# A change to a kernel

A Trainium2 kernel in Tile. Each change is traced through the code before it is run; then its result is given, and at the end why.

## The inputs

From the reference program:

~~~python
kernel_name = 'mk_macaron_d4_jaxref_r8_278f67'
~~~

The reference program's inputs, by name, type and shape:

~~~text
L0_attn_x: float32 [1, 2048, 128]
L0_attn_Wq: float32 [128, 1024]
L0_attn_Wk: float32 [128, 256]
L0_attn_Wv: float32 [128, 256]
L0_attn_Wconv: float32 [1536, 4]
L0_attn_Wa: float32 [128, 16]
L0_attn_Walpha: float32 [128, 16]
L0_attn_Wb: float32 [128, 4]
L0_attn_A_log: float32 [16]
L0_attn_dt_bias: float32 [16]
L0_attn_norm_w: float32 [64]
L0_attn_Wo: float32 [1024, 128]
L0_ffn_router_w: float32 [8, 128]
L0_ffn_router_b: float32 [8]
L0_ffn_expert_w: float32 [8, 128, 128]
L0_ffn_expert_b: float32 [8, 128]
L1_attn_W_in: float32 [128, 384]
L1_attn_b_in: float32 [384]
L1_attn_W_out: float32 [128, 128]
L1_attn_b_out: float32 [128]
L1_ffn_rw1: float32 [128, 128]
L1_ffn_rb1: float32 [128]
L1_ffn_rw2: float32 [128, 8]
L1_ffn_rb2: float32 [8]
L1_ffn_we1: float32 [8, 128, 512]
L1_ffn_be1: float32 [8, 512]
L1_ffn_we2: float32 [8, 512, 128]
L1_ffn_be2: float32 [8, 128]
L2_attn_guidance_trajectories: float32 [64, 128]
L2_ffn_router_gate: float32 [8, 128]
L2_ffn_w_gate: float32 [8, 512, 128]
L2_ffn_router_up: float32 [8, 128]
L2_ffn_w_up: float32 [8, 512, 128]
L2_ffn_router_down: float32 [8, 512]
L2_ffn_w_down: float32 [8, 128, 512]
L3_attn_a: float32 [128]
L3_attn_b: float32 [128]
L3_attn_w_out: float32 [128, 128]
L3_attn_b_out: float32 [128]
L3_ffn_router_w: float32 [128, 16]
L3_ffn_wg_r: float32 [16, 128, 32]
L3_ffn_wu_r: float32 [16, 128, 32]
L3_ffn_wd_r: float32 [16, 32, 128]
L3_ffn_wg_s: float32 [2, 128, 64]
L3_ffn_wu_s: float32 [2, 128, 64]
L3_ffn_wd_s: float32 [2, 64, 128]
~~~

## The kernel

This version passes the check below. Parts that the changes do not touch are left out, as marked.

~~~python
from contextlib import ExitStack
import numpy as np
import concourse.bass as bass
import concourse.tile as tile
from concourse import bass_utils, mybir
from concourse._compat import with_exitstack
F32 = mybir.dt.float32
BF16 = mybir.dt.bfloat16
AF = mybir.ActivationFunctionType
ALU = mybir.AluOpType
AX = mybir.AxisListType
PSUM = bass.MemoryType.PSUM
DRAM = bass.MemoryType.DRAM
P = 128
T = 2048
NT = T // P
BLK = 512
NB = T // BLK
# ... lines 19 to 22 left out
class Net:
    def __init__(self, ctx, tc, ins):
        self.tc, self.nc, self.ins = tc, tc.nc, ins
        nc = self.nc
        self.cpool = ctx.enter_context(tc.tile_pool(name="const", bufs=1))
        self.x = self.keep("x", [P, T])
        for b in range(NB):
            nc.sync.dma_start(self.x[:, blk(b)], ins["xT"][:, blk(b)])
        c = self.load("c128", [P, C_END])
        self.vec = self.load("vec", [P, V_END])
        self.row = self.keep("row", [P, R_END])
        nc.sync.dma_start(self.row, ins["row"].partition_broadcast(P))
        self.ident = c[:, C_ID : C_ID + P]
        self.upto = c[:, C_M : C_M + P]
        self.band = c[:, C_PT : C_PT + 3 * P].rearrange("p (k s) -> p k s", k=3)
        self.sela = c[:, C_SA : C_SA + 64].rearrange("p (i r) -> p i r", i=2)
        self.rev = {8: c[:, C_R8 : C_R8 + 8], 16: c[:, C_R16 : C_R16 + 16]}
        self.ident_bf = self.half("ident_bf", self.ident)
        with self.tc.tile_pool(name="sel", bufs=1) as pool:
            for name in ("sel8", "sel16"):
                sel = self.load(name, list(_SHAPES[name]), pool, tag="sel")
                setattr(self, name, self.half(f"{name}_bf", sel, P))
        self.avg = self.keep("avg", [P, P])
        nc.vector.memset(self.avg, 1.0 / P)
        self.center = self.keep("center", [P, P])
        self.quarter = self.keep("quarter", [P, 4, P])
        nc.gpsimd.memset(self.quarter, 0.0)
        for i in range(4):
            nc.gpsimd.memset(self.quarter[32 * i : 32 * i + 1, i, :], 1.0)
        nc.vector.tensor_tensor(self.center, self.ident, self.avg, ALU.subtract)
        self.eps = self.keep("eps", [P, 2])
        nc.vector.memset(self.eps[:, 0:1], 1e-5)
        nc.vector.memset(self.eps[:, 1:2], 1e-6)
    def keep(self, name, shape):
        return self.cpool.tile(shape, F32, tag=name, name=name)
    def half(self, name, src, rows=None, pool=None):
# ... lines 59 to 64 left out
    def load(self, name, shape, pool=None, tag=None):
        t = (pool or self.cpool).tile(shape, F32, tag=tag or name, name=name)
        self.nc.sync.dma_start(t, self.ins[name])
        return t
    def col(self, at):
        return self.vec[:, at : at + 1]
    def layernorm(self, pool):
        nc, tc = self.nc, self.tc
        xn = pool.tile([P, T], F32, tag="xn", name="xn")
        with tc.tile_pool(name="ln_s", bufs=2) as sp, tc.tile_pool(
# ... lines 75 to 96 left out
    def norm(self, sp, bank, b, xn=None, temp=None, wait=1):
# ... lines 98 to 129 left out
    def first_of_max(self, sp, l, E, k, oh=None):
# ... lines 131 to 143 left out
    def weights(self, sp, l, E, mode):
# ... lines 145 to 152 left out
        if mode != "top1":
# ... lines 154 to 156 left out
            _, oh2 = self.first_of_max(sp, l2, E, 2)
# ... lines 158 to 177 left out
    def rows_in_parts(self, sp, bank, cmb, rows):
# ... lines 179 to 193 left out
        ct = rows(3 * n, BF16)
# ... lines 195 to 197 left out
    def rows_stored(self, bank, cmb, ct, dp):
# ... lines 199 to 205 left out
        d = dp.tile([16, BLK], F32, tag="ct", name="rt_cd", bufs=4)[0:n]
# ... lines 207 to 209 left out
    def logits(self, sp, bank, src, w, E, bias=None):
# ... lines 211 to 218 left out
        if bias is None:
# ... lines 220 to 240 left out
        except StopIteration as end:
            return end.value
def blk(b):
    return slice(b * BLK, (b + 1) * BLK)
def tok(b, i):
    return slice(b * BLK + i * P, b * BLK + (i + 1) * P)
# ... lines 247 to 254 stand in the diff
        self.kp = ctx.enter_context(net.tc.tile_pool(name="f_r", bufs=1))
        self.dp = ctx.enter_context(net.tc.tile_pool(name="f_d", bufs=1, space=DRAM))
        self.kept, self.turn = {}, {}
    def rows(self, n, dtype):
        if n not in self.kept:
            count = 2 if dtype == BF16 else 1
            self.kept[n] = [
                self.kp.tile([P, BLK], dtype, tag=f"ct{n}{k}", name=f"f_ct{n}{k}") for k in range(count)
            ]
            for t in self.kept[n]:
                self.net.nc.gpsimd.memset(t, 0.0)
            self.turn[n] = 0
        self.turn[n] += 1
        return self.kept[n][self.turn[n] % len(self.kept[n])]
    def temp(self, name):
        return self.sp.tile([P, BLK], F32, tag="t", name=name, bufs=self.temps)
    def work(self, name):
        if not self.works:
            return self.temp(name)
        return self.sp.tile([P, BLK], F32, tag="j", name=name, bufs=self.works)
# ... lines 275 to 281 stand in the diff
        return self.pp.tile([P, BLK], F32, tag="y", name=name, bufs=1)
    def bank(self, name):
        return self.pp.tile([P, BLK], F32, tag="sm", name=name, bufs=self.small)
    def bank2(self, name):
        return self.pp.tile([P, 2 * BLK], BF16, tag="sm", name=name, bufs=self.small)
    def norm(self, b, xn=None, temp=None, wait=1):
        return self.net.norm(self.sp, self.bank, b, xn, temp, wait)
    def logits(self, src, w, E, bias=None):
        return self.net.logits(self.sp, self.bank, src, w, E, bias)
    def router(self, l, E, mode, rows=None):
        cmb = yield from self.net.weights(self.sp, l, E, mode)
        return (yield from self.net.rows_in_parts(self.sp, self.bank2, cmb, rows or self.rows))
    def stored(self, l, E, mode):
        cmb = yield from self.net.weights(self.sp, l, E, mode)
        return (yield from self.net.rows_stored(self.bank, cmb, self.work("f_cf"), self.dp))
    def fetch(self, place, d, first):
        rows = d[first : first + 4].rearrange("e t -> (e t)")
        self.net.nc.sync.dma_start(place.rearrange("p e t -> p (e t)"), rows.partition_broadcast(P))
        return place
    def spread(self, sel, ct):
        cb = self.pp.tile([P, BLK], F32, tag="cb", name="cb", bufs=4 - self.small)
        self.net.nc.tensor.matmul(cb, lhsT=sel, rhs=ct, start=True, stop=True)
        return cb
    def run(self, steps):
        steps[0].head()
        for step, after in zip(steps, steps[1:] + [None]):
            if after is not None:
                after.head()
            step.body()
class Step:
    def __init__(self, head, body):
        made = []
        self.head = lambda: made.append(whole(head()))
        self.body = lambda: whole(body(made[0]))
class Weave:
    def __init__(self, slack, beside):
        self.slack, self.beside = slack, beside
        self.clock, self.active, self.waiting = 0, [], []
        self.done, self.made, self.late = set(), {}, None
        self.requests = []
    def job(self, name, after, parts, slack=None):
        self.waiting.append((name, set(after), parts, slack))
    def request(self, name, after, may, bring):
        self.requests.append((name, after, may, bring))
    def start(self, name, parts, slack):
        self.active.append([self.clock, name, parts(), slack])
    def step(self, job):
        try:
            job[0] = self.clock + next(job[2]) + (self.slack if job[3] is None else job[3])
        except StopIteration as end:
            self.made[job[1]] = end.value
            self.done.add(job[1])
            self.active.remove(job)
    def pump(self):
        for each in list(self.waiting):
            count = sum(job[3] is None for job in self.active)
            if each[1] <= self.done and (each[3] is not None or count < self.beside):
                self.waiting.remove(each)
                self.start(each[0], *each[2:])
        for job in list(self.active):
            if self.clock >= job[0]:
                self.step(job)
        while self.requests and self.requests[0][1] in self.done and self.requests[0][2]():
            name, _, _, bring = self.requests.pop(0)
            bring()
            self.done.add(name)
    def finish(self, needs):
        while not needs <= self.done:
            mine = [job for job in self.active if job[1] in needs]
            if mine:
                self.step(mine[0])
                continue
            mine = [each for each in self.waiting if each[0] in needs]
# ... lines 355 to 357 left out
            elif self.late is not None:
# ... lines 359 to 367 left out
    def end_late(self):
        (name, parts), self.late = self.late, None
        whole(parts)
        self.done.add(name)
    def run(self, bodies):
        for name, needs, body in bodies:
            if self.late is not None and self.late[0][0] != name[0]:
                self.end_late()
            self.finish(set(needs))
            parts, count = body(), 0
            for more in parts:
                self.clock += 1
                count += 1
                if more == "late":
                    self.late = name, parts
                    break
                if count == 2 and self.late is not None:
                    self.end_late()
                self.pump()
            else:
                self.done.add(name)
        if self.late is not None:
            self.end_late()
# ... lines 391 to 409 left out
def gated_attention(net, w):
    nc, tc = net.nc, net.tc
    with ExitStack() as ctx:
        kp = ctx.enter_context(tc.tile_pool(name="ga_k", bufs=1))
        xn = net.layernorm(kp)
        pp = ctx.enter_context(tc.tile_pool(name="ga_p", bufs=2, space=PSUM))
        def half(name, src, rows=None):
            return net.half(f"ga_{name}", src, rows, kp)
        with tc.tile_pool(name="ga_c", bufs=1) as cp:
# ... lines 419 to 422 left out
        sp = ctx.enter_context(tc.tile_pool(name="ga_s", bufs=2))
# ... lines 424 to 435 left out
        for each in diags:
            for d in each:
                nc.gpsimd.memset(d.rearrange("p b c d -> p (b c d)"), 0.0)
        def temp(name):
# ... lines 440 to 442 left out
        def rows_of(parts, n, name):
# ... lines 444 to 447 left out
        def small(tag, n):
# ... lines 449 to 522 left out
        def prepare(b, out):
# ... lines 524 to 553 left out
            rows = sp.tile([12, BLK], BF16, tag="krows", name="ga_krows", bufs=1)
# ... lines 555 to 572 left out
        def chunk(b, i, p, made):
# ... lines 574 to 623 left out
            if not last:
# ... lines 625 to 642 left out
                st = state[:, p]
# ... lines 644 to 703 left out
        def output(b, made):
# ... lines 705 to 753 left out
        for _ in prepare(0, made[0]):
            pass
        for b in range(NB):
# ... lines 757 to 760 left out
            active = []
            while todo or active:
                if todo and len(active) < 4:
                    active.append(todo.pop(0))
                active = [s for s in active if next(s, active) is not active]
                next(beside, None)
                next(beside, None)
            for _ in beside:
                pass
        for _ in output(NB - 1, made[NB - 1]):
            pass
def moe_silu(net, fl, w):
    nc = net.nc
    def routed(xn, router):
        r_ps = fl.bank("f1_r_ps")
        nc.tensor.matmul(r_ps, lhsT=w["rw1"], rhs=xn, start=True, stop=True)
        r1 = fl.work("f1_r1")
# ... lines 778 to 780 left out
        l = yield from fl.logits(src, w["rw2"], 8, net.row[:, R_RB2 : R_RB2 + 8])
        return (yield from router(l, 8, "top2"))
    def body(b, xn, weights):
# ... lines 784 to 807 left out
        spread, biases = weights()
# ... lines 809 to 822 left out
        t = fl.temp("f1_t")
# ... lines 824 to 826 left out
def silu_steps(net, fl, w, more):
    routed, products = moe_silu(net, fl, w)
    def head(b):
        xn = yield from fl.norm(b)
        return xn, (yield from routed(xn, fl.router))
    def body(b, made):
        xn, ct = made
        spread = lambda e: fl.spread(net.sel8[:, e, :], ct)
        beside = more.get(b, iter(()))
        for _ in products(b, xn, lambda: (spread, lambda y: net.biases(y, w["be2"], ct, True))):
            next(beside, None)
            yield
        for _ in beside:
            pass
    return [Step(lambda b=b: head(b), lambda made, b=b: body(b, made)) for b in range(NB)]
class Slots:
    HT, TILES = 2 * BLK // P, 2 * 2 * BLK // P + 7
    def __init__(self, net, w, ctx):
        nc, tc = net.nc, net.tc
        self.net, self.w = net, w
        kp = self.kp = ctx.enter_context(tc.tile_pool(name="s_k", bufs=1))
        dp = self.dp = ctx.enter_context(tc.tile_pool(name="s_d", bufs=1, space=DRAM))
        keep = lambda name, shape, dtype=F32: kp.tile(shape, dtype, tag=name, name=f"s_{name}")
        n, m = self.HT, self.TILES
        w["be2f"] = keep("be2f", [8, P])
        nc.sync.dma_start(w["be2f"], net.ins["be2"][0:8])
        self.run = keep("run", [P, 8, n])
        nc.vector.memset(self.run, 1.0)
        nc.vector.memset(self.run[:, :, 0:1], 0.0)
        one = keep("one", [P, 24])
        nc.vector.memset(one, 1.0)
        self.one = one
        self.number = keep("number", [P, 24])
        nc.vector.tensor_tensor_scan(self.number, one, one, -1.0, ALU.mult, ALU.add)
        self.full = keep("full", [P, 8])
        nc.vector.tensor_scalar(self.full, self.number[:, 0:8], float(P), None, ALU.mult)
        self.oh = [keep(f"oh{k}", [P, 2, n, 8]) for k in range(2)]
        self.cmb = [keep(f"cmb{k}", [P, n, 8]) for k in range(2)]
        self.share = [keep(f"share{k}", [P, 2, n]) for k in range(2)]
# ... lines 866 to 871 stand in the diff
            nc.sync.dma_start(
                d.rearrange("(s r) d -> s (r d)", s=m).rearrange("s (k c) -> s k c", c=BLK),
                zeros.unsqueeze(1).to_broadcast([m, P * P // BLK, BLK]),
            )
        self.rows_of = {}
    def route(self, b, sp, bank, temp, held):
        nc, net, w = self.net.nc, self.net, self.w
        k, at = b // 2, slice(4 * (b % 2), 4 * (b % 2) + 4)
        xn = yield from net.norm(sp, bank, b, temp("s_xn"), temp, 3)
# ... lines 881 to 884 left out
        r = temp("s_r")
# ... lines 886 to 889 left out
        xt = self.rows_of[b] = held("s_xt")
# ... lines 891 to 893 left out
        l = yield from net.logits(sp, bank, src, w["rw2"], 8, net.row[:, R_RB2 : R_RB2 + 8])
# ... lines 895 to 898 left out
        mx, _ = net.first_of_max(sp, l, 8, 1, oh1)
# ... lines 900 to 921 left out
    def sort(self, k, bank, temp):
        nc, net, n = self.net.nc, self.net, self.HT
        oh = self.oh[k]
        space = temp("s_sort")
        m, total, before = (space[:, i * n * 8 : (i + 1) * n * 8] for i in range(3))
# ... lines 927 to 930 left out
        tiles = lambda a: a.rearrange("p (t e) -> p t e", e=8)
# ... lines 932 to 940 left out
        nc.vector.tensor_tensor_scan(
            before, self.run.rearrange("p e t -> p (e t)"), total, 0.0, ALU.mult, ALU.add
# ... lines 943 to 963 left out
        slot = self.slot[k]
        nc.vector.tensor_copy(slot, place.rearrange("p j t -> p (j t)"))
        for t in range(n):
            rows = self.rows_of[2 * k + t // 4][:, t % 4 * P : (t % 4 + 1) * P]
            for j in range(2):
                at = slot[:, j * n + t : j * n + t + 1]
                nc.gpsimd.indirect_dma_start(self.xd[k], bass.IndirectOffsetOnAxis(at, 0), rows, None)
# ... lines 971 to 979 left out
    def load(self, k, fl):
        nc = self.net.nc
        places = [fl.mid("s_x") for _ in range(2)]
        places = [p[:, i, :] for p in places for i in range(4)]
        for at, tiles in zip(places, self.groups()):
            n = len(tiles) * P
            nc.sync.dma_start(
                at[:, 0:n].rearrange("p (s d) -> p s d", d=P),
                self.xd[k][tiles[0] * P : tiles[0] * P + n].rearrange("(s p) d -> p s d", p=P),
            )
        return places
        yield
    def body(self, k, behind):
        nc, net, fl, w = self.net.nc, self.net, behind.fl, self.w
        if k == 0:
            behind.free -= 3
            self.wide = [fl.wide("s_w") for _ in range(3)]
        xs = behind.weave.made["loaded", 0, k]
        groups = self.groups()
        weights = lambda s: self.wide[s // 2 % 2][:, s % 2 * 2 : s % 2 * 2 + 2, :].rearrange("p a b -> p (a b)")
        biases, turned, sums = {}, {}, {}
        def fetch(s):
# ... lines 1002 to 1005 left out
            nc.vector.tensor_copy(weights(s), src)
# ... lines 1007 to 1009 left out
        def turn(g):
# ... lines 1011 to 1016 left out
            turned[g] = fl.temp("s_xf")
            nc.scalar.copy(turned[g][:, 0:n], ps[:, 0:n])
        def first(s):
            ps = fl.h("s_h_ps")
            x = turned[s // 4][:, s % 4 * P : (s % 4 + 1) * P]
            for c in range(4):
                at = slice(c * P, (c + 1) * P)
                nc.tensor.matmul(ps[:, at], lhsT=weights(s)[:, at], rhs=x, start=True, stop=True)
# ... lines 1025 to 1028 left out
        def second(s):
# ... lines 1030 to 1034 left out
            for c in range(4):
                at = slice(c * P, (c + 1) * P)
                nc.tensor.matmul(
                    y, lhsT=h[:, at], rhs=weights(s)[:, 512 + c * P : 512 + (c + 1) * P], start=c == 0, stop=c == 3
                )
            if s == groups[g][-1]:
                n = len(groups[g]) * P
                ys = fl.temp("s_ys")
# ... lines 1043 to 1060 left out
        if k:
            behind.free += 3
    def combine(self, b, fl):
        nc, net, n = self.net.nc, self.net, self.HT
        k, first = b // 2, 4 * (b % 2)
        got = [fl.work(f"s_g{j}") for j in range(2)]
# ... lines 1067 to 1075 left out
        ct = fl.work("s_ct")[0:8]
# ... lines 1077 to 1089 left out
        yield 2
        xb = net.x[:, blk(b)]
        nc.vector.tensor_tensor(xb, ps, xb, ALU.add)
        yield 1
class FullAttention:
    K, KS = 72, 75
    BETWEEN = 16
# ... lines 1097 to 1103 stand in the diff
        self.qd = [dp.tile([4, 3, 32, BLK], BF16, name=f"fa_qd{b}") for b in range(NB)]
        self.kd = [dp.tile([3, P, BLK], BF16, name=f"fa_kd{b}") for b in range(NB)]
        self.dd = slots.dp.tile([NB, 16, BLK], F32, tag="dd", name="fa_dd")
        self.dr = slots.dp.tile([NB, 16, BLK], F32, tag="dr", name="fa_dr")
        self.one = kp.tile([3, BLK], BF16, tag="one", name="fa_one")
        nc.gpsimd.memset(self.one, 1.0)
        self.zero = kp.tile([3, BLK], BF16, tag="zero", name="fa_zero")
        nc.gpsimd.memset(self.zero, 0.0)
        w.update(Weights(net, kp, ["wqk", "wv1"]))
        o = kp.tile([P, NB - 1, BLK], F32, tag="o", name="fa_o")
        self.heads_of = [o[:, b, :] for b in range(NB - 1)]
        self.heads_of.append(slots.kp.tile([P, BLK], F32, tag="o3", name="fa_o3"))
        self.xn = kp.tile([P, T], F32, tag="xn", name="fa_xn")
        self.stacks, self.values_of, self.shifted, self.max_of = {}, {}, {}, {}
        self.late, self.late_max = [], None
        self.tiles = self.first_pass()
    def narrow(self, name):
        return self.pp.tile([P, BLK], F32, tag=self.tag, name=name, bufs=self.banks)
    def project(self, b, bank, sp, temp):
        nc, net, w = self.net.nc, self.net, self.w
# ... lines 1124 to 1127 left out
        def split(f, name):
            parts = sp.tile([P, 3, BLK], BF16, tag="fa_parts", name=name)
            split3(nc, parts, f, temp("fa_f_r"))
# ... lines 1131 to 1135 left out
        f = temp("fa_f")
# ... lines 1137 to 1144 left out
        f = temp("fa_f")
# ... lines 1146 to 1152 left out
    def in_front(self, fl):
        self.pp, self.tag, self.banks = fl.pp, "sm", 2
        self.first_values = self.values(0)
        def all_of(b):
            yield from self.project(b, fl.h, fl.sp, fl.temp)
            next(self.first_values)
            yield
        def beside():
            yield from fl.norm(2, self.xn[:, blk(2)])
            yield from all_of(2)
            for _ in range(48):
                next(self.tiles)
                yield
        steps = [
            Step(lambda b=b: fl.norm(b, self.xn[:, blk(b)]), lambda _, b=b: all_of(b)) for b in range(2)
        ]
        return steps, beside()
    def load_keys(self, g, b):
        nc = self.net.nc
        if b == 0:
            ks = self.ep.tile([self.KS, NB, 4, BLK], BF16, tag="ks", name="fa_ks")
            self.stacks[g] = ks
            nc.sync.dma_start(
                ks[self.K : self.KS].rearrange("p b h t -> p (b h) t"),
                self.one.unsqueeze(1).to_broadcast([3, 4 * NB, BLK]),
            )
        ks = self.stacks[g]
        for j in range(3):
            rows = self.kd[b][j, 32 * g : 32 * g + 32].rearrange("(f h) t -> f (h t)", h=4)
            nc.sync.dma_start(
                ks[24 * j : 24 * j + 24, b].rearrange("p h t -> p (h t)"),
                rows.unsqueeze(0).to_broadcast([3, 8, 4 * BLK]),
            )
    def load_queries(self, g, b):
        nc, K = self.net.nc, self.K
        qs = self.ep.tile([self.KS, 4, BLK], BF16, tag="qs", name="fa_qs", bufs=5)
        self.shifted[g, b] = qs
        rows = self.qd[b][g].rearrange("i (f h) t -> (i f) (h t)", h=4)
        nc.sync.dma_start(
            qs[0:K].rearrange("p h t -> p (h t)"), rows.unsqueeze(0).to_broadcast([3, 24, 4 * BLK])
        )
        nc.sync.dma_start(qs[K : self.KS], self.zero.unsqueeze(1).to_broadcast([3, 4, BLK]))
    def values(self, g):
        nc, net = self.net.nc, self.net
        v = self.ep.tile([P, NT, P], F32, tag="v", name="fa_v")
        self.values_of[g] = v
        for b in range(NB):
            ps = self.narrow("fa_v_ps").rearrange("p (i c) -> p i c", i=4)
            for i in range(4):
                nc.tensor.matmul(
                    ps[:, i, :],
                    lhsT=self.xn[:, tok(b, i)],
                    rhs=self.w["wv1"][:, g, :],
                    start=True,
                    stop=True,
                )
            bv = net.row[:, R_BV + g * P : R_BV + (g + 1) * P]
            nc.vector.tensor_tensor(
                v[:, 4 * b : 4 * b + 4, :], ps, bv.unsqueeze(1).to_broadcast([P, 4, P]), ALU.add
            )
            yield
    def tile(self, u, k):
        nc = self.net.nc
        g, b = self.units[u]
        if k == 0:
            self.max_of[u] = self.ep.tile([P, 4, 4, NB], F32, tag="mx", name="fa_mx", bufs=3)
        mx, qs, ks = self.max_of[u], self.shifted[g, b], self.stacks[g]
        c, h, i = k // 16, k // 4 % 4, k % 4
        s1 = self.narrow("fa_s1")
        nc.tensor.matmul(
            s1, lhsT=qs[:, h, i * P : (i + 1) * P], rhs=ks[:, c, h, :], start=True, stop=True
        )
        nc.vector.tensor_reduce(mx[:, h, i, c : c + 1], s1, AX.X, ALU.max)
        if k == 63:
            nm = self.ep.tile([P, 16], F32, tag="nm", name="fa_nm")
            nc.vector.tensor_reduce(
                nm, self.max_of.pop(u).rearrange("p h i c -> p (h i) c"), AX.X, ALU.max, negate=True
            )
            self.late_max = self.shift(qs, nm)
    def shift(self, qs, nm):
        nc, K = self.net.nc, self.K
        ps = self.narrow("fa_m_ps")[0:16, 0:P]
# ... lines 1235 to 1243 left out
    def first_pass(self):
        units, split = self.units, self.BETWEEN
        order = [(0, k) for k in range(48)] + [(1, k) for k in range(split)]
        order += [(0, k) for k in range(48, 64)] + [(1, k) for k in range(split, 64)]
        order += [(u, k) for u in range(2, len(units)) for k in range(64)]
        since, more = 0, iter(())
        for u, k in order:
            self.tile(u, k)
            since += 1
            if k == 63:
# ... lines 1254 to 1267 stand in the diff
            yield
        for _ in self.late_max:
            pass
    def weighted(self, g, b):
        nc = self.net.nc
        ks, qs, v = self.stacks[g], self.shifted.pop((g, b)), self.values_of[g]
# ... lines 1274 to 1280 left out
        for n in range(NT):
            exs = []
            for half in range(2):
# ... lines 1284 to 1296 left out
                exs.append(ex)
            yield 1
            self.flush()
            self.late.append(lambda n=n, exs=exs: sums(n, exs))
        def gather():
            avs = self.temp("fa_avs")
# ... lines 1303 to 1308 left out
        self.late.append(gather)
    def flush(self):
        for each in self.late:
            each()
        self.late.clear()
    def temp(self, name):
        return self.sp.tile([P, BLK], F32, tag="t", name=name, bufs=4)
    def output(self, b, sp, bank, temp):
        nc, net = self.net.nc, self.net
# ... lines 1318 to 1329 stand in the diff
        nc.tensor.matmul(y, lhsT=self.w["wout1"], rhs=den, start=True, stop=True)
        yield 2
        xb = net.x[:, blk(b)]
        nc.vector.scalar_tensor_tensor(xb, y, net.col(V_BO), xb, ALU.add, ALU.add)
        yield 1
    def run(self):
        tc = self.net.tc
        with ExitStack() as ctx:
            self.sp = ctx.enter_context(tc.tile_pool(name="fa_s", bufs=2))
            self.pp = ctx.enter_context(tc.tile_pool(name="fa_p", bufs=1, space=PSUM))
            self.tag, self.banks = "n", 3
            with tc.manual_schedule(engines={mybir.EngineType.PE, mybir.EngineType.DVE}):
                def last_block():
                    b = NB - 1
                    yield from self.net.norm(self.sp, self.narrow, b, self.xn[:, blk(b)])
                    yield from self.project(b, self.narrow, self.sp, self.temp)
                for tiles in last_block():
                    for _ in range(tiles):
                        next(self.tiles)
                next(self.first_values)
                while self.late_max is None:
# ... lines 1351 to 1386 stand in the diff
        self.last = kp.tile([P, 1], F32, tag="last", name="g_last")
        self.before = kp.tile([P, P + 1], F32, tag="before", name="g_before")
        self.scanned = kp.tile([P, 1], F32, tag="scanned", name="ss_last")
        self.mids, self.halves, self.weighed = {}, {}, {}
        self.free = 4
        self.places = None
    def constants(self):
        nc, net, gt = self.net.nc, self.net, self.w["gt"]
        gsq = self.fl.work("g_gsq")[0:64, 0:P]
# ... lines 1396 to 1409 left out
    def norm(self, b, xn=None):
        fl = self.fl
        if xn is None:
            xn = fl.sp.tile([P, BLK], F32, tag="xn", name="ln_xn", bufs=3)
        return fl.norm(b, xn, fl.work, 3)
    def run(self):
        fl = self.fl
        weave = self.weave = Weave(2, 2)
        order = [("slots", 0, k) for k in range(2)]
# ... lines 1419 to 1422 left out
        order += [("glu", 0, 0), ("down", 1, 3)] + [("glu", 0, b) for b in range(1, NB)]
        order += [("glu", 1, b) for b in range(NB)]
        self.in_slots(weave)
# ... lines 1426 to 1429 left out
        keep = [each for each in order if each[0] not in ("down", "slots") and each[:2] != ("glu", 1)]
        bodies = []
        for b in range(NB):
            norm = lambda b=b: self.norm(b, self.fl.work("ln_xt"))
            weave.job(("scanned", 0, b), [("glu", 0, b)], norm)
            after = [("scanned", 0, b), "constants"] + ([("scan", 0, b - 1)] if b else [])
            weave.job(("scan", 0, b), after, lambda b=b: self.scan(b))
        for name in order:
            kind, k, b = name
            after = keep[: max(keep.index(name) - 2, 0)][-1:] if name in keep else []
            if kind == "slots":
                bodies.append((name, [("loaded", 0, b)], lambda k=b: self.slots.body(k, self)))
            elif kind == "in":
                after = after + rests[kind, k](b)
                weave.job(("head", k, b), after, lambda b=b: self.in_head(b))
                for what, first in (("gate", 0), ("up", 8)):
                    self.request(what, name, ("head", k, b), first)
                    weave.job((what, k, b), [(what, "all", k, b)], lambda a=(what, k, b): self.scale(*a), 0)
                bodies.append((name, [("gate", k, b)], lambda k=k, b=b: self.inner(k, b)))
            elif kind == "down":
                weave.job(("turn", k, b), [("in", k, b)], lambda k=k, b=b: self.down_head(k, b))
                self.request("mid", name, ("turn", k, b), 0)
                weave.job(("mid", k, b), [("mid", "half", k, b)], lambda k=k, b=b: self.lead(k, b), 0)
                bodies.append((name, [("mid", k, b), ("mid", "all", k, b)], lambda k=k, b=b: self.down(k, b)))
                if k == 0:
                    after = [name, "constants"] + ([("guided", 0, b - 1)] if b else [])
                    weave.job(("guided", 0, b), after, lambda b=b: self.guided(b))
            else:
                after = after + rests[kind, k](b)
                after += [("down", 1, 3)] if k else [("down", 1, 2)] if b > 1 else []
                weave.job(("last", k, b), after, lambda k=k, b=b: self.glu_input(k, b))
                weave.job(("routed", k, b), [("last", k, b)], lambda k=k, b=b: self.glu_head(k, b))
                bodies.append((name, [("last", k, b)], lambda k=k, b=b: self.glu(k, b)))
        ET = mybir.EngineType
        with self.net.tc.manual_schedule(engines={ET.PE, ET.DVE, ET.Activation}):
            weave.run(bodies)
    def request(self, what, name, after, first):
        _, k, b = name
        place = self.halves[what, k, b] = []
        def bring(half):
            d = self.weave.made[after][1]
            place.append(self.fl.fetch(self.fl.wide("f2_xs"), d, first + 4 * half))
            self.free -= 1
        for half in range(2):
            self.weave.request(
                (what, ("half", "all")[half], k, b), after, lambda: self.free > 0, lambda h=half: bring(h)
            )
    def in_slots(self, weave):
# ... lines 1478 to 1489 stand in the diff
    def in_head(self, b):
        fl = self.fl
        xn = yield from self.norm(b)
        l = yield from fl.logits(lambda i: xn[:, i * P : (i + 1) * P], self.w["rgu2"], 8)
        ct, d = yield from fl.stored(l, 8, "top2")
        return xn, d
    def scale(self, what, k, b):
        yield 10
        xn = self.weave.made["head", k, b][0]
# ... lines 1499 to 1502 left out
    def inner(self, k, b):
        nc, fl, w, weave = self.net.nc, self.fl, self.w, self.weave
        mid = self.mids[k, b] = fl.mid("f2_mid")
        for what, wt in (("gate", w["wg2"]), ("up", w["wu2"])):
            weave.finish({(what, k, b)})
            halves = self.halves.pop((what, k, b))
            for c in range(4):
# ... lines 1510 to 1520 left out
                if what == "gate":
                    nc.scalar.activation(mid[:, c, :], ps, AF.Silu)
                else:
                    nc.vector.tensor_tensor(mid[:, c, :], mid[:, c, :], ps, ALU.mult)
# ... lines 1525 to 1527 left out
    def down_head(self, k, b):
        nc, net, fl, mid = self.net.nc, self.net, self.fl, self.mids[k, b]
        ps = fl.bank("f2_lt_ps")
        for c in range(4):
            nc.tensor.matmul(
                ps[32 * c : 32 * c + 32], lhsT=self.w["rd2"][:, c, :], rhs=mid[:, c, :], start=True, stop=True
            )
        lt = fl.work("f2_lt")
# ... lines 1536 to 1546 left out
        return (yield from fl.stored(l, 8, "top2"))
    def scaled(self, k, b):
        mid, halves = self.mids[k, b], self.halves["mid", k, b]
        for e in range(8):
            for c in range(4):
                ms = self.fl.temp("f2_ms")
                self.net.nc.vector.tensor_tensor(ms, mid[:, c, :], halves[e // 4][:, e % 4, :], ALU.mult)
                yield e, c, ms
    def lead(self, k, b):
        yield 10
        ahead = self.weighed[k, b] = self.scaled(k, b)
        return [next(ahead) for _ in range(3)]
    def down(self, k, b):
        nc, fl = self.net.nc, self.fl
        y = fl.y("f2_y")
        queue, ahead = self.weave.made["mid", k, b], self.weighed.pop((k, b))
        while queue:
            more = next(ahead, None)
            if more is not None:
                queue.append(more)
            e, c, ms = queue.pop(0)
            nc.tensor.matmul(
                y,
                lhsT=self.w["wd2"][:, c, e, :],
# ... lines 1571 to 1578 left out
        self.mids.pop((k, b))
        self.net.add_to_x(b, y, 0.5)
        yield
    def guided(self, b):
        nc, net, fl, gt, last = self.net.nc, self.net, self.fl, self.w["gt"], self.last
        by_tile = lambda a: a.rearrange("p (i d) -> p i d", i=4)
        small = lambda tag: fl.sp.tile([P, 4], F32, tag=f"g_{tag}", name=f"g_{tag}", bufs=1)
        def length(out, src):
            sq = fl.work("g_sq")
# ... lines 1588 to 1606 left out
        mag, an, valid, rv, rs, mw = (small(k) for k in ("mag", "an", "valid", "rv", "rs", "mw"))
        dn = fl.work("g_dn")
        nc.scalar.copy(dn, ps)
        yield 1
        yield from length(mag, dn)
# ... lines 1612 to 1619 left out
        yield from length(an, dn)
# ... lines 1621 to 1632 left out
        m, r = small("m"), small("r")
# ... lines 1634 to 1644 left out
        wt = fl.work("g_wt")[0:64]
# ... lines 1646 to 1653 left out
        t = by_tile(fl.work("g_t"))
# ... lines 1655 to 1660 left out
        tr = by_tile(fl.work("g_tr"))
# ... lines 1662 to 1693 left out
    def glu_input(self, k, b):
        if (k, b) == (1, 0):
            self.inputs = self.fl.mid("f3_xn")
        return (yield from self.norm(b, self.inputs[:, b, :] if k else None))
    def glu_head(self, k, b):
        fl, xn = self.fl, self.weave.made["last", k, b]
        l = yield from fl.logits(lambda i: xn[:, i * P : (i + 1) * P], self.w["rw3"], 16)
        def rows(n, _):
# ... lines 1702 to 1708 stand in the diff
    def glu(self, k, b):
        nc, net, fl, w = self.net.nc, self.net, self.fl, self.w
        xn = self.weave.made["last", k, b]
        self.weave.beside, self.weave.slack = 3, 0
        y = fl.y("f3_y")
        queue = []
        def second():
            c, h = queue.pop(0)
            nc.tensor.matmul(y, lhsT=w["wd3"][:, c, :], rhs=h, start=c == 4, stop=c == 3)
        for c in (4, 0, 1, 2, 3):
            at = slice(c * P, (c + 1) * P)
            g_ps = fl.h("f3_g")
            nc.tensor.matmul(g_ps, lhsT=w["wg3"][:, at], rhs=xn, start=True, stop=True)
            h = fl.temp("f3_h")
# ... lines 1723 to 1725 left out
            nc.tensor.matmul(u_ps, lhsT=w["wu3"][:, at], rhs=xn, start=True, stop=True)
            if c == 0:
                self.weave.finish({("routed", k, b)})
            if c < 4:
                cb = fl.spread(net.sel16[:, c, :], self.weave.made["routed", k, b])
# ... lines 1731 to 1734 left out
            queue.append((c, h))
# ... lines 1736 to 1738 left out
        yield "late"
# ... lines 1740 to 1745 left out
    def scan(self, b):
        nc, net, fl, xn = self.net.nc, self.net, self.fl, self.weave.made["scanned", 0, b]
        bx = fl.work("ss_bx")
        nc.vector.tensor_scalar(bx, xn, net.col(V_B), None, ALU.mult)
        y = fl.work("ss_y")
# ... lines 1751 to 1755 left out
        nc.tensor.matmul(o, lhsT=self.w["wout3"], rhs=y, start=True, stop=True)
# ... lines 1757 to 1759 left out
_SHAPES = {
# ... lines 1761 to 1765 left out
    "rgu2": (P, 16), "rd2": (P, 4, 32), "wg2": (P, 8, 512), "wu2": (P, 8, 512), "wd2": (P, 4, 8, P),
    "gt": (64, P),
    "rw3": (P, 16), "wg3": (P, 640), "wu3": (P, 640), "wd3": (P, 5, P), "wout3": (P, P),
}
class Weights(dict):
    def __init__(self, net, pool, names):
        super().__init__()
        self.net, self.pool = net, pool
        for name in names:
            self[name] = net.load(name, list(_SHAPES[name]), pool)
    def parts(self, names):
        with self.net.tc.tile_pool(name="w_parts", bufs=2) as pool:
            for name in names:
                rows, n = _SHAPES[name]
                src = self.net.load(name, [rows, n], pool, tag="src")
                rest = pool.tile([rows, n], F32, tag="rest", name=f"{name}_r")
                self[name] = self.pool.tile([P, 3, n], BF16, tag=name, name=f"{name}_3")
                self.net.nc.gpsimd.memset(self[name], 0.0)
                split3(self.net.nc, self[name][0:rows], src, rest)
@with_exitstack
def macaron_kernel(ctx: ExitStack, tc: tile.TileContext, ins, out):
    nc = tc.nc
    net = Net(ctx, tc, ins)
    w = Weights(net, net.cpool, ["rw0"])
    w.parts(["eb0", "be2"])
    with tc.tile_pool(name="w_l0", bufs=1) as wp:
        w.update(Weights(net, wp, ["w0", "wz", "wq", "wk", "wv", "wo"]))
        with ExitStack() as c:
            fl = Flow(net, c, 1)
            fl.run(moe_top1(net, fl, w))
        gated_attention(net, w)
    small = ctx.enter_context(tc.tile_pool(name="w_small", bufs=1))
    w.update(Weights(net, small, ["rw1", "rw2", "we"]))
    w.update(Weights(net, small, ["wout1", "rgu2", "rd2", "gt"]))
    slots = Slots(net, w, ctx)
    with ExitStack() as outer:
        fa = FullAttention(net, w, outer, slots)
        with ExitStack() as c:
            w.update(Weights(net, c.enter_context(tc.tile_pool(name="w_f0", bufs=1)), ["w0"]))
            fl = Flow(net, c, 2)
            p, beside = fa.in_front(fl)
# ... lines 1807 to 1816 stand in the diff
    c = np.zeros((P, C_END), f)
    c[:, C_ID : C_ID + P] = np.eye(P)
    c[:, C_M : C_M + P] = i[:, None] <= i[None, :]
    for k, (first, shift) in enumerate(((True, 0), (False, 0), (False, P))):
        d, s = i[:, None] - 1 - shift, i[None, :]
        n = np.minimum(s, 8) if first else np.full_like(s, 8)
# ... lines 1823 to 1827 left out
        at = C_SA + 32 * k
# ... lines 1829 to 1848 left out
def _layout(t):
    a = {}
    a["xT"] = t["L0_attn_x"][0].T
    a.update(_constants())
# ... lines 1853 to 1880 left out
    a["wg2"] = t["L2_ffn_w_gate"].transpose(2, 0, 1)
    a["wu2"] = t["L2_ffn_w_up"].transpose(2, 0, 1)
    a["wd2"] = t["L2_ffn_w_down"].transpose(2, 0, 1).reshape(4, P, 8, P).transpose(1, 0, 2, 3)
    a["gt"] = t["L2_attn_guidance_trajectories"]
    a["rw3"] = t["L3_ffn_router_w"]
# ... lines 1886 to 1888 left out
    a["wg3"] = both("L3_ffn_wg_r", "L3_ffn_wg_s")
    a["wu3"] = both("L3_ffn_wu_r", "L3_ffn_wu_s")
    a["wd3"] = np.concatenate(
        [t["L3_ffn_wd_r"].reshape(4, P, P), t["L3_ffn_wd_s"].reshape(1, P, P)]
    ).transpose(1, 0, 2)
    a["wout3"] = t["L3_attn_w_out"].T
# ... lines 1895 to 1916 left out
def kernel(**inputs):
    import concourse.bacc as _bacc
    from concourse.bass_utils import run_bass_kernel_spmd as _run
# ... lines 1920 to 1934 left out
~~~

## The check

Each version is built for the chip and then run in the instruction-level simulator with its race detector on. The run must end, and the outputs must be finite and agree with the reference within bounds. A version can fail by a data race, a semaphore race, a deadlock, NaN or inf, wrong values, a read of memory that it has not written, or a refusal by the build. The simulator fills memory that was never written with NaN and refuses most reads of bytes that still belong to an earlier tile. Tile gives a tile its slot at its first write; tiles of one tag take their slots in the order in which the code first writes them, while other ready work may be reordered; a deadlock over slots is found when the kernel is built.

## Change 1, to the kernel above

~~~diff
--- before.py
+++ after.py
@@ -247,8 +247,8 @@
 def over(a, n):
     return a.unsqueeze(2).to_broadcast([a.shape[0], a.shape[1], n])
 class Flow:
-    def __init__(self, net, ctx, large, temps=5, works=0, small=2):
-        self.net, self.temps, self.works, self.small = net, temps, works, small
+    def __init__(self, net, ctx, large, temps=5, works=0, small=2, mids=None):
+        self.net, self.temps, self.works, self.small, self.mids = net, temps, works, small, mids
         self.sp = ctx.enter_context(net.tc.tile_pool(name="f_s", bufs=small))
         self.pp = ctx.enter_context(net.tc.tile_pool(name="f_p", bufs=2, space=PSUM))
         self.large = large
@@ -275,7 +275,7 @@
     def wide(self, name):
         return self.sp.tile([P, 4, BLK], F32, tag="wide", name=name, bufs=self.large)
     def mid(self, name):
-        return self.sp.tile([P, 4, BLK], F32, tag="mid", name=name, bufs=2)
+        return self.mids.tile([P, 4, BLK], F32, tag="mid", name=name)
     def h(self, name):
         return self.pp.tile([P, BLK], F32, tag="h", name=name, bufs=3)
     def y(self, name):
@@ -866,6 +866,7 @@
         self.slot = [keep(f"slot{k}", [P, 2 * n], mybir.dt.uint32) for k in range(2)]
         self.expert = [keep(f"expert{k}", [P, 24], mybir.dt.uint32) for k in range(2)]
         self.xd = [dp.tile([m * P, P], F32, tag=f"x{k}", name=f"s_xd{k}") for k in range(2)]
+        self.rd = dp.tile([P, BLK], F32, tag="rows", name="s_rd")
         self.yd = [dp.tile([m * P, P], F32, tag=f"y{k}", name=f"s_yd{k}") for k in range(2)]
         zeros = net.quarter[1 : 1 + m].rearrange("p i t -> p (i t)")
         for d in self.xd:
@@ -1097,7 +1098,9 @@
     def __init__(self, net, w, ctx, slots):
         nc, tc = net.nc, net.tc
         self.net, self.w, self.slots = net, w, slots
-        self.units = [(g, b) for g in range(4) for b in range(NB)]
+        self.units = [(g, b) for g in range(2) for b in range(NB)]
+        self.units += [(2, 0), (2, 1), (3, 0), (3, 1), (2, 2), (3, 2), (2, 3), (3, 3)]
+        self.fresh = [u for u in range(15) if self.units[u + 1][0] > max(g for g, _ in self.units[: u + 1])]
         dp = ctx.enter_context(tc.tile_pool(name="fa_d", bufs=1, space=DRAM))
         self.kp = kp = ctx.enter_context(tc.tile_pool(name="fa_k", bufs=1))
         self.ep = ctx.enter_context(tc.tile_pool(name="fa_e", bufs=2))
@@ -1254,14 +1257,14 @@
                 since = 0
             if since in (3, 6) and self.late_max is not None:
                 next(self.late_max)
-            if u > 0 and units[u][1] == NB - 1 and units[u][0] < 3:
+            if u in self.fresh:
                 if k == 0:
-                    more = self.values(units[u][0] + 1)
+                    more = self.values(units[u + 1][0])
                 if k % 16 == 14:
                     next(more)
             if u > 0 and k in (24, 28, 32, 36) and u + 1 < len(units):
                 g, b = units[u + 1]
-                if b == 0:
+                if u in self.fresh:
                     self.load_keys(g, (k - 24) // 4)
                 if k == 24:
                     self.load_queries(g, b)
@@ -1318,12 +1321,12 @@
         dense = lambda d: d[b].rearrange("h (c t) -> (h c) t", t=64)
         rc = sp.tile([P, 64], F32, tag="rc", name="fa_rc", bufs=1)
         nc.sync.dma_start(rc, dense(self.dd))
-        yield 8
+        yield 6
         nc.vector.reciprocal(rc, rc)
         nc.sync.dma_start(dense(self.dr), rc)
         den = temp("fa_den")
         nc.sync.dma_start(den, self.dr[b].unsqueeze(1).to_broadcast([16, 8, BLK]))
-        yield 8
+        yield 6
         nc.vector.tensor_tensor(den, self.heads_of[b], den, ALU.mult)
         yield 1
         y = bank("fa_y")
@@ -1351,36 +1354,39 @@
                     next(self.tiles)
                 for _ in range(14):
                     next(self.tiles)
-                clock, active = 0, []
+                clock, active, ended = 0, [], None
                 for g, b in self.units:
                     for step, tiles in enumerate(self.weighted(g, b)):
                         for _ in range(tiles):
                             next(self.tiles, None)
                         clock += 1
-                        if g == 3 and b and step == 4:
-                            active.append([clock, self.behind(b - 1)])
+                        if ended is not None and step == 4:
+                            active.append([clock, self.behind(ended)])
                         for each in list(active):
                             if clock >= each[0]:
                                 more = next(each[1], None)
                                 if more is None:
                                     active.remove(each)
                                 else:
-                                    each[0] = clock + more
+                                    each[0] = clock + more + 1
+                    ended = b if g == 3 else None
                 self.flush()
                 for _, each in active:
                     whole(each)
     def behind(self, b):
         yield from self.output(b, self.sp, self.narrow, self.temp)
-        if b < 2:
-            temp = lambda name: self.sp.tile([P, BLK], F32, tag="st", name=name, bufs=3)
-            yield from self.slots.route(b, self.sp, self.narrow, temp, temp)
+        temp = lambda name: self.sp.tile([P, BLK], F32, tag="st", name=name, bufs=2)
+        held = lambda name: self.sp.tile([P, BLK], F32, tag="sx", name=name, bufs=2)
+        yield from self.slots.route(b, self.sp, self.narrow, temp, held)
+        if b == 2:
+            self.net.nc.sync.dma_start(self.slots.rd, self.slots.rows_of[b])
         if b == 1:
             yield from self.slots.sort(0, self.narrow, self.temp)
 class Behind:
-    def __init__(self, net, fl, w, ctx, out, slots, fa):
+    def __init__(self, net, fl, w, ctx, out, slots, fa, late):
         nc = net.nc
         self.net, self.fl, self.w, self.out = net, fl, w, out
-        self.slots, self.fa = slots, fa
+        self.slots, self.fa, self.late = slots, fa, late
         kp = self.kp = ctx.enter_context(net.tc.tile_pool(name="f_k", bufs=1))
         self.gut = kp.tile([P, 64], F32, tag="gut", name="g_gut")
         self.rate = kp.tile([P, 1], F32, tag="ah", name="ss_ah")
@@ -1478,12 +1484,25 @@
         fl, slots = self.fl, self.slots
         held = lambda name: fl.sp.tile([P, BLK], F32, tag="xn", name=name, bufs=3)
         weave.job(("loaded", 0, 0), [], lambda: slots.load(0, fl))
-        weave.job(("route", 0, 2), [], lambda: slots.route(2, fl.sp, fl.bank, fl.work, held))
-        weave.job("output", [], lambda: self.fa.output(NB - 1, fl.sp, fl.bank, fl.work))
-        weave.job(("route", 0, 3), ["output"], lambda: slots.route(3, fl.sp, fl.bank, fl.work, held))
-        weave.job(("sort", 0, 1), [("route", 0, 2), ("route", 0, 3)], lambda: slots.sort(1, fl.bank, fl.work))
+        weave.job("output", [("loaded", 0, 0)], lambda: self.fa.output(NB - 1, fl.sp, fl.bank, fl.work), 0)
+        def rows():
+            rows = slots.rows_of[2] = held("s_xt")
+            self.net.nc.sync.dma_start(rows, slots.rd)
+            return rows
+            yield
+        def load(*names):
+            self.w.update(Weights(self.net, self.late, names))
+            return
+            yield
+        weave.job("rows", ["output"], rows, 0)
+        weave.job("wg2", ["output"], lambda: load("wg2"), 0)
+        route = lambda: slots.route(3, fl.sp, fl.bank, fl.work, held)
+        weave.job(("route", 0, 3), ["output"], route, 0)
+        sort = lambda: slots.sort(1, fl.bank, fl.work)
+        weave.job(("sort", 0, 1), ["rows", ("route", 0, 3)], sort, 0)
+        weave.job(("loaded", 0, 1), [("sort", 0, 1)], lambda: slots.load(1, fl), 0)
+        weave.job("weights", [("loaded", 0, 1)], lambda: load("wu2", "wd2", "rw3", "wg3", "wu3", "wd3", "wout3"), 0)
         weave.job("constants", [("sort", 0, 1)], self.constants)
-        weave.job(("loaded", 0, 1), [("sort", 0, 1)], lambda: slots.load(1, fl))
         for b in range(NB):
             after = [("slots", 0, b // 2)] + ([("sort", 0, 1)] if b < 2 else [])
             weave.job(("combined", 0, b), after, lambda b=b: slots.combine(b, fl))
@@ -1702,7 +1721,7 @@
             if (k, b) < (0, 2):
                 return fl.rows(n, BF16)
             if self.places is None:
-                self.places = fl.sp.tile([P, 8, BLK], BF16, tag="mid", name="f3_ct", bufs=2)
+                self.places = fl.mids.tile([P, 8, BLK], BF16, tag="mid", name="f3_ct")
                 self.net.nc.gpsimd.memset(self.places, 0.0)
             return self.places[:, 4 * k + b, :]
         return (yield from fl.router(l, 16, "top2p", rows))
@@ -1807,10 +1826,10 @@
             a = silu_steps(net, fl, w, {NB - 1: beside})
             fl.run(moe_top1(net, fl, w) + [a[0], a[1], p[0], p[1], a[2], a[3]])
         fa.run()
-    late = ctx.enter_context(tc.tile_pool(name="w_late", bufs=1))
-    w.update(Weights(net, late, ["wg2", "wu2", "wd2", "rw3", "wg3", "wu3", "wd3", "wout3"]))
     with ExitStack() as c:
-        Behind(net, Flow(net, c, 4, 5, 6, 3), w, c, out, slots, fa).run()
+        mids = c.enter_context(tc.tile_pool(name="f_m", bufs=2))
+        late = c.enter_context(tc.tile_pool(name="w_late", bufs=1))
+        Behind(net, Flow(net, c, 4, 5, 6, 3, mids), w, c, out, slots, fa, late).run()
 def _constants():
     f = np.float32
     i = np.arange(P)
~~~

### Trace

1. The diff, hunk by hunk.
- `Flow.__init__` and `mid`: tag "mid" moves from pool `f_s` (bufs=2) to a pool `mids` handed in; the default is None.
- `Slots`: a DRAM tile `rd` [P, BLK], tag "rows".
- `FullAttention.__init__`: `units` reordered for groups 2 and 3; new list `fresh`.
- `first_pass`: `values` and `load_keys` are triggered by `u in self.fresh`, touching tags "v" and "ks".
- `output`: two waits go from 8 to 6.
- `run` and `behind`: job starts, spacing, tags "st" (3 to 2) and "sx" (2), and a store to `rd`.
- `Behind.__init__` and `in_slots`: a `late` pool, jobs "rows", "wg2" and "weights", and changed dependencies.
- `glu_head` and `macaron_kernel`: `places` from `mids`; pools `f_m` and `w_late` open before the Flow.

2. Does a Flow built without `mids` call `mid`? The printed callers are `Slots.load`, `inner` and `glu_input`, all run from `Behind`, whose Flow gets `mids`. The pool has bufs=2, as the tag had. `places` is [P, 8, BLK] BF16 = 8 KiB, equal to [P, 4, BLK] F32. This closes on the call `Flow(net, c, 4, 5, 6, 3, mids)`.

3. `rd`: written by `dma_start(self.slots.rd, self.slots.rows_of[b])` at b == 2 and read by `dma_start(rows, slots.rd)` in job "rows". Both are tile accesses, 128 x 512 F32 on each side, and the write comes first in the code because `fa.run()` ends with `whole(each)` for every active job. The Trainium skill says that two DMAs on one queue are not ordered and that a completion wait is needed; Tile tracks this read-after-write and places that wait.

4. The new units by index: 0-3 = (0,0..3); 4-7 = (1,0..3); 8 = (2,0); 9 = (2,1); 10 = (3,0); 11 = (3,1); 12 = (2,2); 13 = (3,2); 14 = (2,3); 15 = (3,3). `fresh` takes each u whose successor has a group above the maximum so far: u=3 (group 1), u=7 (group 2), u=9 (group 3). Formerly group 3 was fetched at u=11. The lists are consistent: all 16 pairs occur once.

5. Slots for the group tiles. `self.ep` has bufs=2, and `v = self.ep.tile([P, NT, P], F32, tag="v", ...)` gives no bufs of its own. So `v` of group 2 takes group 0's slot and `v` of group 3 takes group 1's. The same holds for "ks". Question: has group 1 been fully read when group 3 is first written?

6. How far the first pass runs ahead. `in_front` consumes 48 tiles. `last_block` feeds more, then `while self.late_max is None:` runs on; `late_max` is set by tile (0,63), which is number 48+16+16 = 80 in `order`. Tiles beyond (0,47) need the last block's keys, and `BETWEEN = 16` tiles of unit 1 fill that stretch, so `last_block` does not pass 80. Then `for _ in range(14)` brings the total to 94. Weighted unit 0 starts with 94 tiles consumed.

7. Tiles per weighted unit. Some of `weighted` is left out, so its yields are not all seen. The printed order bounds them: unit 15's weighted pass needs all 1024 tiles plus its shift, and 15 units have run by then. With r per unit, 94 + 15r must exceed 1024, so r is at least 63. The 16 steps of `n` against 64 tiles per unit suggest 64. With r=64, weighted unit 7, which is (1,3), runs while the total goes from 94+448 = 542 to 606. With r=63 it runs from 535 to 598.

8. Group 3's first write of "v". At u=9, k=0 `more = self.values(3)` is made; at k=14 `next(more)` issues four matmuls and `nc.vector.tensor_tensor(v[:, 0:4, :], ps, ...)`. That is tile index 64*9+14 = 590. It falls inside weighted unit 7: 48 tiles in with r=64, near n=12, and 55 in with r=63, near n=13 or 14. A larger r only lengthens the lead. The remaining `sums(n, exs)` calls for group 1, up to n=15, stand later in the code; the last come from `flush` in unit 8. The body of `sums` is left out, but `v = self.values_of[g]` is fetched in `weighted` for its value product, and `sums` is the deferred part applied to each `exs`.

9. Can the scheduler move the write past those readers? The region is under `tc.manual_schedule(engines={PE, DVE})`, so both engines keep code order. DVE reaches the `tensor_tensor` into `v` of group 3, which needs a slot. One slot holds group 2, whose weighted passes lie ahead; the other holds group 1, whose last PE reads are still to come.

10. Can PE reach those reads while DVE stands? After the values matmul, PE must run tiles 591 onward, 15 of them with r=64 and 7 with r=63, before unit 7 ends. Each takes `self.narrow`, tag "n" with `self.banks` = 3, and each bank is freed by `nc.vector.tensor_reduce(mx..., s1, ...)` on DVE. The values bank occupies one; at most two more tiles fit. Those reduces stand behind the blocked write on DVE. PE stops, the reads of group 1 never issue, and the slot never frees: a cycle DVE write -> `v` slot -> PE reads -> bank -> DVE.

11. Contrast with the earlier timing: group 2's write at u=7, k=14 is tile 462, while weighted unit 3, the last of group 0, ends at 94+256 = 350. Group 3 at u=11 was tile 718, against 606 for group 1. Both were clear by about 110 tiles. The new trigger at 590 comes before 606.

12. "ks" for group 3: `load_keys` at u=9, k=24 is index 600, again before 606 with r=64. It is a DMA on the sync queue, which is not in the manual set, so it can be held while other ready work goes on. First use is u=10, index 640, after unit 7. This closes by itself.

13. "st" and "sx" in `behind`: `held` rows of blocks 0 and 1 fill both "sx" slots until `sort(0)` reads them. Block 2's route starts two units after block 1's; the clock counts that settle it are left out. It lies after unit 12, later than step 10 in any case.

14. The Behind jobs move weight loads into `late`, a pool with one slot per name, and each name in the former list is loaded once: "wg2", then the other seven. Whether each first reader comes after its job depends on unprinted lines in `rests`, so this stays open, and it too comes after step 10.

15. Weighing: the cycle in step 10 follows from code order on two manually scheduled engines, two "v" slots and three banks, for any r that lets the pass work at all. What remains uncertain is the hidden body of `weighted`. A deadlock over slots is expected, found when the kernel is built.

Verdict before the run: it deadlocks (chance of passing: 8 in 100).

### Result

The version deadlocked.

~~~text
DeadlockException: Deadlock detected!
Tile fa_ks_10550 (needed by I-10551, InstDMACopy from kernel.py::1178) is waiting for a slot of tag 'ks' of pool 'fa_e' (bufs=2); all of that tag's slots are held by fa_ks_7826, fa_ks_9629.
Tile fa_qs_11464 (needed by I-11465, InstDMACopy from kernel.py::1194) is waiting for a slot of tag 'qs' of pool 'fa_e' (bufs=5); all of that tag's slots are held by fa_qs_10102, fa_qs_10555, fa_qs_11023, fa_qs_9181, fa_qs_9634.
Tile fa_v_10480 (needed by I-10486, InstTensorTensor from kernel.py::1213) is waiting for a slot of tag 'v' of pool 'fa_e' (bufs=2); all of that tag's slots are held by fa_v_7756, fa_v_9559.
Tile fa_s1_10503 (needed by I-10504, InstMatmult from kernel.py::1225) is waiting for a slot of tag 'n' of pool 'fa_p' (bufs=3); all of that tag's slots are held by fa_s1_10492, fa_s1_10495, fa_v_ps_10481.
If the tiles on a line above must be live at the same time, raise bufs= for their tag or give some of them another tag.
  line 1950, in kernel: with tile.TileContext(nc) as tc:
~~~

## Trying a fix

Steps 8 to 10 found it: `fa_v_10480` is group 3's first write, with both "v" slots held by `fa_v_7756` and `fa_v_9559`; `fa_v_ps_10481` and two `fa_s1` tiles fill the three "n" banks. The write must move behind group 1's last reads.

~~~diff
--- before.py
+++ after.py
@@ -1258,7 +1258,7 @@
             if since in (3, 6) and self.late_max is not None:
                 next(self.late_max)
-            if u in self.fresh:
+            if u - 1 in self.fresh:
                 if k == 0:
-                    more = self.values(units[u + 1][0])
+                    more = self.values(units[u][0])
                 if k % 16 == 14:
                     next(more)
~~~

With 64 tiles per weighted unit, group 3's values move to tiles 654 to 702: after unit 7 ends at 606, before unit 10 reads them at 734. Groups 1 and 2 finish at 318 and 574, before 350 and 606. Keys keep their place: their DMA can wait from 600 until group 1 leaves, and tile 640 is their first reader. Hidden risks are the count of "st" and "sx" tiles in `behind` and readers of the late weights. Chance of passing: 77 in 100.

The patched version passed the check.

The pass confirms that the later trigger cures the fault; the patched version was not run on a chip. The rate of 64 in the forecast rests on left-out lines. The patch gives up some lead: the values of groups 1 and 2, never at fault, also come one unit later, and no run tested their move alone. A third "v" slot was another place to mend, at 8 KiB per partition; no run tried it, and whether the memory has room for it is not shown.

## Why change 1 failed

Under `tc.manual_schedule`, PE and DVE keep code order, so a write that waits for a slot must not stand in front of the work that lets the holder's last readers issue, beyond what the free banks absorb. The rule comes from the code's in-order engines and slot counts. Before the change group 3 was triggered at u=11, and by then group 1 had been read.

On a chip. The build stops while the instructions are being ordered, so no program exists and nothing reaches a chip.

The trace in hindsight. Steps 8 to 10 decided it: the write at 590, the group 1 reads behind it, three banks. Those steps hold, and in step 11 the comparisons 462 against 350, 718 against 606 and 590 against 606 hold when recounted.

The rate of 64 per unit and the content of `sums` rested on left-out lines; the patched version, with group 3's first write at 654, fits them but does not measure them. Step 12's finding that "ks" at 600 closes by itself is borne out: the patch leaves `load_keys` alone and passes, so the waiting keys were a consequence. The doubts in steps 13 and 14, on "sx" and the late weights, are closed for the check by the pass, since those lines are unchanged there.

To carry over. When a change reorders units that prefetch into a two-slot tag on manually ordered engines, count the index of the new tile's first write against the index at which the old holder's last reader is issued, and then the banks PE can fill in between.
